# Moving the shifted-row head write of the feed-forward stage (`Y1` column 0) from the Pool queue to the Vector queue, in a pipelined macaron FFN / attention kernel with hand-placed semaphores

A Trainium2 kernel in raw Bass, reviewed for correctness before it was run.

## The reference

~~~python
import numpy as np
import jax
import jax.numpy as jnp
def _softmax(x, axis=-1):
    return jax.nn.softmax(x, axis=axis)
def _gelu(x):
    return jax.nn.gelu(x, approximate=True)
def _silu(x):
    return jax.nn.silu(x)
def _sigmoid(x):
    return jax.nn.sigmoid(x)
def _layernorm(x, axis=-1, eps=1e-05):
    m = jnp.mean(x, axis=axis, keepdims=True)
    v = jnp.var(x, axis=axis, keepdims=True)
    return (x - m) / jnp.sqrt(v + eps)
def _scatter_add(tgt, idx, src, axis=0):
    return tgt.at[idx].add(src)
def _segment_sum(src, seg, n):
    return jax.ops.segment_sum(src, seg, n)
kernel_name = 'mk_macaron_d1_jaxref_r8_60bd49'
def setup_inputs(seed: int=0):
    np.random.seed(seed)
    _w = jnp.asarray
    def _L0_attn_setup():
        import jax, jax.numpy as jnp
        import numpy as np
        D = 128
        key = jax.random.key(seed)
        k0, k1, k2, k3 = jax.random.split(key, 4)
        x = jax.random.normal(k0, (4, 256, D), dtype=jnp.float32)
        Wk = jax.random.normal(k1, (D, D), dtype=jnp.float32) * 0.02
        Wq = jax.random.normal(k2, (D, D), dtype=jnp.float32) * 0.02
        Wv = jax.random.normal(k3, (D, D), dtype=jnp.float32) * 0.02
        return {'x': x, 'Wk': Wk, 'Wq': Wq, 'Wv': Wv}
    _L0_attn_in = _L0_attn_setup()
    def _L0_ffn_setup():
        import jax, jax.numpy as jnp
        import numpy as np
        DIM = 128
        DEPTH = 2
        HEADS = 8
        DIM_HEAD = 64
        WINDOW = 64
        INNER = HEADS * DIM_HEAD
        HID = int(DIM * 4 * 2 / 3)
        B, N = (2, 1024)
        QK_SCALE = 8.0
        def shift_token(t):
            t1, t2 = jnp.split(t, 2, axis=-1)
            t2 = jnp.pad(t2, ((0, 0), (1, 0), (0, 0)))[:, :-1]
            return jnp.concatenate([t1, t2], axis=-1)
        def l2norm(t):
            return t / jnp.clip(jnp.linalg.norm(t, axis=-1, keepdims=True), 1e-12)
        def rotate_half(x):
            x1, x2 = jnp.split(x, 2, axis=-1)
            return jnp.concatenate([-x2, x1], axis=-1)
        def rotary_xpos(q, k):
            n = q.shape[-2]
            half_idx = jnp.arange(0, DIM_HEAD, 2, dtype=jnp.float32)
            inv_freq = 1.0 / 10000.0 ** (half_idx / DIM_HEAD)
            t = jnp.arange(n, dtype=jnp.float32)
            freqs = t[:, None] * inv_freq[None, :]
            freqs = jnp.concatenate([freqs, freqs], axis=-1)
            base = (half_idx + 0.4 * DIM_HEAD) / (1.4 * DIM_HEAD)
            power = (t - n // 2) / float(WINDOW // 2)
            scale = base[None, :] ** power[:, None]
            scale = jnp.concatenate([scale, scale], axis=-1)
            cos, sin = (jnp.cos(freqs), jnp.sin(freqs))
            q = q * cos * scale + rotate_half(q) * sin * scale
            k = k * cos / scale + rotate_half(k) * sin / scale
            return (q, k)
        def local_attention(q, k, v):
            b, h, n, d = q.shape
            w = n // WINDOW
            bq = q.reshape(b, h, w, WINDOW, d) * QK_SCALE
            bk = k.reshape(b, h, w, WINDOW, d)
            bv = v.reshape(b, h, w, WINDOW, d)
            def look_around(t):
                p = jnp.pad(t, ((0, 0), (0, 0), (1, 0), (0, 0), (0, 0)))
                return jnp.concatenate([p[:, :, :w], p[:, :, 1:]], axis=3)
            bk, bv = (look_around(bk), look_around(bv))
            bt = jnp.arange(n).reshape(w, WINDOW)
            btp = jnp.pad(bt, ((1, 0), (0, 0)), constant_values=-1)
            btk = jnp.concatenate([btp[:w], btp[1:]], axis=1)
            sim = jnp.einsum('bhwid,bhwjd->bhwij', bq, bk)
            i = bt[:, :, None]
            j = btk[:, None, :]
            mask = (i < j) | (i > j + WINDOW) | (j == -1)
            sim = jnp.where(mask, -jnp.finfo(sim.dtype).max, sim)
            attn = jax.nn.softmax(sim, axis=-1)
            out = jnp.einsum('bhwij,bhwjd->bhwid', attn, bv)
            return out.reshape(b, h, n, d)
        def _layer(x, wqkv, qs, ksc, wo, lg, lb, w1, b1, w2, b2):
            b, n, _ = x.shape
            h = shift_token(x)
            qkv = h @ wqkv
            q, k, v = jnp.split(qkv, 3, axis=-1)
            to_heads = lambda t: t.reshape(b, n, HEADS, DIM_HEAD).transpose(0, 2, 1, 3)
            q, k, v = (to_heads(q), to_heads(k), to_heads(v))
            q = l2norm(q) * qs
            k = l2norm(k) * ksc
            q, k = rotary_xpos(q, k)
            o = local_attention(q, k, v)
            o = o.transpose(0, 2, 1, 3).reshape(b, n, INNER)
            x = x + o @ wo
            h = shift_token(x)
            mu = h.mean(-1, keepdims=True)
            var = h.var(-1, keepdims=True)
            h = (h - mu) / jnp.sqrt(var + 1e-05) * lg + lb
            h = h @ w1 + b1
            a, g = jnp.split(h, 2, axis=-1)
            h = a * jax.nn.gelu(g, approximate=False)
            x = x + h @ w2 + b2
            return x
        key = jax.random.key(seed)
        ks = jax.random.split(key, 6)
        return {'x': jax.random.normal(ks[0], (B, N, DIM), jnp.float32), 'wqkv': jax.random.normal(ks[1], (DEPTH, DIM, 3 * INNER), jnp.float32) * 0.02, 'q_scale': jnp.ones((DEPTH, DIM_HEAD), jnp.float32), 'k_scale': jnp.ones((DEPTH, DIM_HEAD), jnp.float32), 'wo': jax.random.normal(ks[2], (DEPTH, INNER, DIM), jnp.float32) * 0.02, 'ln_g': jnp.ones((DEPTH, DIM), jnp.float32), 'ln_b': jnp.zeros((DEPTH, DIM), jnp.float32), 'w1': jax.random.normal(ks[3], (DEPTH, DIM, 2 * HID), jnp.float32) * 0.02, 'b1': jnp.zeros((DEPTH, 2 * HID), jnp.float32), 'w2': jax.random.normal(ks[4], (DEPTH, HID, DIM), jnp.float32) * 0.02, 'b2': jnp.zeros((DEPTH, DIM), jnp.float32)}
    _L0_ffn_in = _L0_ffn_setup()
    _d = {'L0_attn_x': _L0_attn_in['x'], 'L0_attn_Wk': _L0_attn_in['Wk'], 'L0_attn_Wq': _L0_attn_in['Wq'], 'L0_attn_Wv': _L0_attn_in['Wv'], 'L0_ffn_wqkv': _L0_ffn_in['wqkv'], 'L0_ffn_q_scale': _L0_ffn_in['q_scale'], 'L0_ffn_k_scale': _L0_ffn_in['k_scale'], 'L0_ffn_wo': _L0_ffn_in['wo'], 'L0_ffn_ln_g': _L0_ffn_in['ln_g'], 'L0_ffn_ln_b': _L0_ffn_in['ln_b'], 'L0_ffn_w1': _L0_ffn_in['w1'], 'L0_ffn_b1': _L0_ffn_in['b1'], 'L0_ffn_w2': _L0_ffn_in['w2'], 'L0_ffn_b2': _L0_ffn_in['b2']}
    _x0 = _d['L0_attn_x']
    _d['L0_attn_x'] = jax.random.normal(jax.random.fold_in(jax.random.key(seed), 1), (8, 1024, 128), dtype=_x0.dtype)
    del _x0
    return _d
def reference(L0_attn_x, L0_attn_Wk, L0_attn_Wq, L0_attn_Wv, L0_ffn_wqkv, L0_ffn_q_scale, L0_ffn_k_scale, L0_ffn_wo, L0_ffn_ln_g, L0_ffn_ln_b, L0_ffn_w1, L0_ffn_b1, L0_ffn_w2, L0_ffn_b2):
    def _L0_attn_ref(x, Wk, Wq, Wv):
        import jax, jax.numpy as jnp
        import numpy as np
        D = 128
        K = x @ Wk
        Q = x @ Wq
        V = x @ Wv
        N = Q.shape[-2]
        d = K.shape[-1]
        scores = jnp.einsum('bnd,bmd->bnm', Q, K) / jnp.sqrt(jnp.float32(d))
        causal = jnp.tril(jnp.ones((N, N), dtype=bool))
        scores = jnp.where(causal[None, :, :], scores, -jnp.inf)
        attn = jax.nn.softmax(scores, axis=-1)
        return attn @ V
    def _L0_ffn_ref(x, wqkv, q_scale, k_scale, wo, ln_g, ln_b, w1, b1, w2, b2):
        import jax, jax.numpy as jnp
        import numpy as np
        DIM = 128
        DEPTH = 2
        HEADS = 8
        DIM_HEAD = 64
        WINDOW = 64
        INNER = HEADS * DIM_HEAD
        HID = int(DIM * 4 * 2 / 3)
        B, N = (2, 1024)
        QK_SCALE = 8.0
        def shift_token(t):
            t1, t2 = jnp.split(t, 2, axis=-1)
            t2 = jnp.pad(t2, ((0, 0), (1, 0), (0, 0)))[:, :-1]
            return jnp.concatenate([t1, t2], axis=-1)
        def l2norm(t):
            return t / jnp.clip(jnp.linalg.norm(t, axis=-1, keepdims=True), 1e-12)
        def rotate_half(x):
            x1, x2 = jnp.split(x, 2, axis=-1)
            return jnp.concatenate([-x2, x1], axis=-1)
        def rotary_xpos(q, k):
            n = q.shape[-2]
            half_idx = jnp.arange(0, DIM_HEAD, 2, dtype=jnp.float32)
            inv_freq = 1.0 / 10000.0 ** (half_idx / DIM_HEAD)
            t = jnp.arange(n, dtype=jnp.float32)
            freqs = t[:, None] * inv_freq[None, :]
            freqs = jnp.concatenate([freqs, freqs], axis=-1)
            base = (half_idx + 0.4 * DIM_HEAD) / (1.4 * DIM_HEAD)
            power = (t - n // 2) / float(WINDOW // 2)
            scale = base[None, :] ** power[:, None]
            scale = jnp.concatenate([scale, scale], axis=-1)
            cos, sin = (jnp.cos(freqs), jnp.sin(freqs))
            q = q * cos * scale + rotate_half(q) * sin * scale
            k = k * cos / scale + rotate_half(k) * sin / scale
            return (q, k)
        def local_attention(q, k, v):
            b, h, n, d = q.shape
            w = n // WINDOW
            bq = q.reshape(b, h, w, WINDOW, d) * QK_SCALE
            bk = k.reshape(b, h, w, WINDOW, d)
            bv = v.reshape(b, h, w, WINDOW, d)
            def look_around(t):
                p = jnp.pad(t, ((0, 0), (0, 0), (1, 0), (0, 0), (0, 0)))
                return jnp.concatenate([p[:, :, :w], p[:, :, 1:]], axis=3)
            bk, bv = (look_around(bk), look_around(bv))
            bt = jnp.arange(n).reshape(w, WINDOW)
            btp = jnp.pad(bt, ((1, 0), (0, 0)), constant_values=-1)
            btk = jnp.concatenate([btp[:w], btp[1:]], axis=1)
            sim = jnp.einsum('bhwid,bhwjd->bhwij', bq, bk)
            i = bt[:, :, None]
            j = btk[:, None, :]
            mask = (i < j) | (i > j + WINDOW) | (j == -1)
            sim = jnp.where(mask, -jnp.finfo(sim.dtype).max, sim)
            attn = jax.nn.softmax(sim, axis=-1)
            out = jnp.einsum('bhwij,bhwjd->bhwid', attn, bv)
            return out.reshape(b, h, n, d)
        def _layer(x, wqkv, qs, ksc, wo, lg, lb, w1, b1, w2, b2):
            b, n, _ = x.shape
            h = shift_token(x)
            qkv = h @ wqkv
            q, k, v = jnp.split(qkv, 3, axis=-1)
            to_heads = lambda t: t.reshape(b, n, HEADS, DIM_HEAD).transpose(0, 2, 1, 3)
            q, k, v = (to_heads(q), to_heads(k), to_heads(v))
            q = l2norm(q) * qs
            k = l2norm(k) * ksc
            q, k = rotary_xpos(q, k)
            o = local_attention(q, k, v)
            o = o.transpose(0, 2, 1, 3).reshape(b, n, INNER)
            x = x + o @ wo
            h = shift_token(x)
            mu = h.mean(-1, keepdims=True)
            var = h.var(-1, keepdims=True)
            h = (h - mu) / jnp.sqrt(var + 1e-05) * lg + lb
            h = h @ w1 + b1
            a, g = jnp.split(h, 2, axis=-1)
            h = a * jax.nn.gelu(g, approximate=False)
            x = x + h @ w2 + b2
            return x
        for l in range(DEPTH):
            x = _layer(x, wqkv[l], q_scale[l], k_scale[l], wo[l], ln_g[l], ln_b[l], w1[l], b1[l], w2[l], b2[l])
        return x
    x = L0_attn_x
    x = x + 0.5 * _L0_ffn_ref(_layernorm(x, axis=-1), L0_ffn_wqkv, L0_ffn_q_scale, L0_ffn_k_scale, L0_ffn_wo, L0_ffn_ln_g, L0_ffn_ln_b, L0_ffn_w1, L0_ffn_b1, L0_ffn_w2, L0_ffn_b2)
    x = x + _L0_attn_ref(_layernorm(x, axis=-1), L0_attn_Wk, L0_attn_Wq, L0_attn_Wv)
    x = x + 0.5 * _L0_ffn_ref(_layernorm(x, axis=-1), L0_ffn_wqkv, L0_ffn_q_scale, L0_ffn_k_scale, L0_ffn_wo, L0_ffn_ln_g, L0_ffn_ln_b, L0_ffn_w1, L0_ffn_b1, L0_ffn_w2, L0_ffn_b2)
    return x
_drawn_inputs = setup_inputs
def setup_inputs(seed=0):
    import zlib
    import numpy as np
    out = dict(_drawn_inputs(seed))
    spreads = {'L0_ffn_q_scale': (1.0, 0.6),
     'L0_ffn_k_scale': (1.0, 0.6),
     'L0_ffn_ln_g': (1.0, 0.6),
     'L0_ffn_ln_b': (0.0, 0.8),
     'L0_ffn_b1': (0.0, 0.8),
     'L0_ffn_b2': (0.0, 0.1)}
    factors = {'L0_attn_Wk': 8.0,
     'L0_attn_Wq': 8.0,
     'L0_attn_Wv': 3.794,
     'L0_ffn_wqkv': 3.327,
     'L0_ffn_wo': 3.308,
     'L0_ffn_w1': 5.301,
     'L0_ffn_w2': 5.221}
    for name, (base, spread) in spreads.items():
        noise = np.random.default_rng([zlib.crc32(name.encode()), seed]).standard_normal(out[name].shape)
        drawn = base * np.exp(spread * noise) if base else spread * noise
        out[name] = jnp.asarray(drawn.astype(out[name].dtype))
    for name, factor in factors.items():
        out[name] = (out[name] * factor).astype(out[name].dtype)
    return out
~~~

## The kernel before

This version failed with a data race:

~~~text
RaceCondition: Serialization hazard (Pool instruction with Q7 core 4 writing SBUF partitions 64-79 then Pool instruction with Q7 core 0 writing SBUF partitions 64-79): the earlier instruction is Pool instruction #43 and engine Pool is only synchronized with Pool instructions through #40 when the current instruction issues; two Q7 cores both reading, or both writing, the same 16 SBUF partitions at the same time can corrupt data and hang the Pool engine (seen on trn2 hardware). Make the Pool engine wait for the earlier instruction's completion before it issues the current one.
Earlier instruction:
I-23880 :  PL TensorTensor wait:S[rot_sin]>=9 out=[dt.float32@T1_set+1024:[[1536, 128], [1, 512]]] in=[dt.float32@T1_set+1024:[[1536, 128], [1, 512]], dt.float32@T2_set:[[1024, 128], [1, 512]]] op=AluOpType.add  update:S[rot_add]++1
Current instruction:
I-23881 :  PL Memset out=[dt.float32@Y1_set+33024:[[516, 64], [1, 1]]] mode=Const constant=0  update:S[y1_head]++1
~~~

~~~python
import numpy as np
import concourse.bass as bass
from concourse import mybir
F32 = mybir.dt.float32
BF16 = mybir.dt.bfloat16
ALU = mybir.AluOpType
ACT = mybir.ActivationFunctionType
AX = mybir.AxisListType
NBATCH, SEQ, DIM = 8, 1024, 128
DEPTH, HEADS, DH, WIN = 2, 8, 64, 64
INNER = HEADS * DH
HID = 341
NPAIR = HEADS // 2
HS = [128, 128, HID - 256]
CH = 256
TPC = CH // 128
WPC = CH // WIN
CPB = SEQ // CH
NCH = NBATCH * CPB
YW = SEQ + 2
NT = NBATCH * SEQ // 128
EPS = 1e-5
ASC = float(1.0 / np.sqrt(np.float32(DIM)))
MASKED = -1e30
C_ID, C_CEN, C_ONE, C_CAU, C_LOC, C_LOC0, C_END = 0, 128, 256, 384, 512, 640, 768
class Queues:
    def __init__(self, nc, ctx):
        self.nc, self.ctx = nc, ctx
        self.items = {e: [] for e in ("tensor", "vector", "scalar", "gpsimd", "sync")}
        self.sems, self.count = {}, {}
    def put(self, engine, fn, waits, sig, inc):
        flat = []
        for w in waits:
            if isinstance(w, (list, tuple)) and not (w and isinstance(w[0], str)):
                flat += [x for x in w if x is not None]
            elif w is not None:
                flat.append(w)
        self.items[engine].append((fn, flat, sig, inc))
        if sig is None:
            return None
        if sig not in self.sems:
            self.sems[sig] = self.ctx.enter_context(self.nc.semaphore(sig))
            self.count[sig] = 0
        self.count[sig] += inc
        return (sig, self.count[sig])
    def pe(self, fn, *waits, sig=None):
        return self.put("tensor", fn, waits, sig, 1)
    def dve(self, fn, *waits, sig=None):
        return self.put("vector", fn, waits, sig, 1)
    def act(self, fn, *waits, sig=None):
        return self.put("scalar", fn, waits, sig, 1)
    def pool(self, fn, *waits, sig=None):
        return self.put("gpsimd", fn, waits, sig, 1)
    def dma(self, fn, *waits, sig=None):
        return self.put("sync", fn, waits, sig, 16)
    def play(self, engine, eng):
        waited = {}
        for fn, waits, sig, inc in self.items[engine]:
            for name, value in waits:
                if waited.get(name, 0) < value:
                    eng.wait_ge(self.sems[name], value)
                    waited[name] = value
            if fn is not None:
                ins = fn(eng)
                if sig is not None:
                    ins.then_inc(self.sems[sig], inc)
def merge(*gens):
    live = [[g, n, 0] for g, n in gens]
    while live:
        live.sort(key=lambda x: (x[2] + 0.5) / x[1])
        item = live[0]
        try:
            next(item[0])
            item[2] += 1
        except StopIteration:
            live.remove(item)
def build_program(nc, a, out, ctx):
    q = Queues(nc, ctx)
    def sb(name, shape, dt=F32):
        return nc.alloc_sbuf_tensor(name, [128] + shape, dt)
    X = sb("X", [NT, 128])
    Y0 = sb("Y0", [NBATCH * YW])
    QB = sb("QB", [2, NPAIR, WPC, 128])
    KT = sb("KT", [2, NPAIR, WIN + CH])
    VP = sb("VP", [2, WPC, INNER])
    OT = sb("OT", [2, NPAIR, CH])
    TAB = sb("TAB", [DEPTH, 4, 8, DH])
    WQKV = sb("WQKV", [DEPTH, 3 * INNER])
    WO = sb("WO", [DEPTH, NPAIR, 128])
    W1 = sb("W1", [DEPTH, 2 * HID])
    W2 = sb("W2", [DEPTH, 3, 128])
    WA = sb("WA", [3, 128])
    CST = sb("CST", [C_END])
    IDB = sb("IDB", [128], BF16)
    MLOC = sb("MLOC", [2, NPAIR, 128], BF16)
    MCAU = sb("MCAU", [128], BF16)
    COLS = sb("COLS", [DEPTH, 16])
    NHALF = sb("NHALF", [16])
    SQ = sb("SQ", [2, INNER])
    T1 = sb("T1", [3, INNER])
    T2 = sb("T2", [2, INNER])
    SS = sb("SS", [2, 16])
    RN = sb("RN", [2, 16])
    P = sb("P", [3, NPAIR, 128])
    PT = sb("PT", [2, NPAIR, 128])
    MX = sb("MX", [3, NPAIR])
    SM = sb("SM", [3, NPAIR])
    RI = sb("RI", [3, NPAIR])
    Y1 = sb("Y1", [2, CH + 2])
    HC = sb("HC", [CH])
    SQL = sb("SQL", [CH])
    RV = sb("RV", [2, 2])
    RB = sb("RB", [TPC, 128])
    HN = sb("HN", [CH])
    G = sb("G", [3, CH])
    H = sb("H", [3, CH])
    YF = sb("YF", [CH])
    ST = sb("ST", [4, 6])
    MV = sb("MV", [4, 2])
    XN = sb("XN", [4, 128])
    PS = nc.alloc_psum_tensor("PS", [128, 8, 512], F32)
    ident = CST[:, C_ID:C_ID + 128]
    center = CST[:, C_CEN:C_CEN + 128]
    ones = CST[:, C_ONE:C_ONE + 1]
    free = [None] * 8
    wreg = VP[:].rearrange("p a b c -> p (a b c)")
    base = wreg[:, 0:4 * 8 * DH].rearrange("p (t m d) -> p t m d", t=4, m=8)
    qk = wreg[:, 2048:2048 + DEPTH * 2 * DH].rearrange("p (l s d) -> p l s d", l=DEPTH, s=2)
    xr = a["L0_attn_x"].rearrange("b (m p) d -> p (b m) d", p=128)
    d_x = [q.dma(lambda e, i=i: e.dma_start(X[:, 8 * i:8 * i + 8, :], xr[:, 8 * i:8 * i + 8, :]), sig=f"load_x{i}")
           for i in range(1)]
    d_c = q.dma(lambda e: e.dma_start(CST[:], a["const"]), sig="load_const")
    q.dma(lambda e: e.dma_start(base, a["table"]), sig="load_scale")
    for l in range(DEPTH):
        for s, n in enumerate(("L0_ffn_q_scale", "L0_ffn_k_scale")):
            d_s = q.dma(lambda e, l=l, s=s, n=n: e.dma_start(qk[:, l, s, :], a[n][l].partition_broadcast(128)),
                        sig="load_scale")
    for l in range(DEPTH):
        q.dma(lambda e, l=l: e.dma_start(WQKV[:, l, :], a["L0_ffn_wqkv"][l]), sig="load_w")
        q.dma(lambda e, l=l: e.dma_start(WO[:, l], a["L0_ffn_wo"][l].rearrange("(n p) m -> p n m", p=128)), sig="load_w")
        q.dma(lambda e, l=l: e.dma_start(W1[:, l, :], a["L0_ffn_w1"][l]), sig="load_w")
        for j in range(3):
            q.dma(lambda e, l=l, j=j: e.dma_start(W2[0:HS[j], l, j, :], a["L0_ffn_w2"][l, 128 * j:128 * j + HS[j], :]),
                  sig="load_w")
            for s in range(2):
                q.dma(lambda e, l=l, j=j, s=s: e.dma_start(
                    COLS[0:HS[j], l, 3 * s + j:3 * s + j + 1],
                    a["L0_ffn_b1"][l, s * HID + 128 * j:s * HID + 128 * j + HS[j]].unsqueeze(1)), sig="load_w")
        for k, n in ((6, "L0_ffn_ln_g"), (7, "L0_ffn_ln_b"), (8, "L0_ffn_b2")):
            q.dma(lambda e, l=l, k=k, n=n: e.dma_start(COLS[:, l, k:k + 1], a[n][l].unsqueeze(1)), sig="load_w")
    for k, n in enumerate(("L0_attn_Wq", "L0_attn_Wk", "L0_attn_Wv")):
        d_w = q.dma(lambda e, k=k, n=n: e.dma_start(WA[:, k, :], a[n]), sig="load_w")
    for i in range(1, 8):
        d_x.append(q.dma(lambda e, i=i: e.dma_start(X[:, 8 * i:8 * i + 8, :], xr[:, 8 * i:8 * i + 8, :]),
                         sig=f"load_x{i}"))
    q.dve(lambda e: e.memset(NHALF[:], -0.5), sig="set")
    q.dve(lambda e: e.memset(QB[:], 0.0), sig="set")
    q.dve(lambda e: e.memset(KT[:], 0.0), sig="set")
    s_set = q.dve(lambda e: e.memset(Y0[64:128, :], 0.0), sig="set")
    q.dve(lambda e: e.tensor_copy(IDB[:], ident), d_c, sig="mask")
    for v, c in ((0, C_LOC), (1, C_LOC0)):
        q.dve(lambda e, v=v, c=c: e.tensor_copy(
            MLOC[:, v], CST[:, c:c + 128].unsqueeze(1).broadcast_to([128, NPAIR, 128])), sig="mask")
    s_mask = q.dve(lambda e: e.tensor_copy(MCAU[:], CST[:, C_CAU:C_CAU + 128]), sig="mask")
    for l in range(DEPTH):
        for t in range(4):
            sc = qk[:, l, t // 2, :].rearrange("p (h d) -> p h d", h=2)
            if t % 2:
                sc = sc[:, ::-1, :]
            sc = sc.unsqueeze(1).broadcast_to([128, 8, 2, 32])
            s_tab = q.dve(lambda e, l=l, t=t, sc=sc: e.tensor_tensor(
                TAB[:, l, t].rearrange("p m (h d) -> p m h d", h=2),
                base[:, t].rearrange("p m (h d) -> p m h d", h=2), sc, ALU.mult), d_s, sig="table")
    b1p = [(l, s, j) for l in range(DEPTH) for s in range(2) for j in range(3)]
    for n, (l, s, j) in enumerate(b1p):
        lo = s * HID + 128 * j
        s_b1m = q.pe(lambda e, l=l, s=s, j=j, lo=lo, n=n: e.matmul(
            PS[0:HS[j], 0, n:n + 1], W1[:, l, lo:lo + HS[j]], COLS[:, l, 7:8], start=True, stop=True),
            d_w, sig="b1_mm")
    for n, (l, s, j) in enumerate(b1p):
        s_b1 = q.dve(lambda e, l=l, s=s, j=j, n=n: e.tensor_tensor(
            COLS[0:HS[j], l, 3 * s + j:3 * s + j + 1], PS[0:HS[j], 0, n:n + 1],
            COLS[0:HS[j], l, 3 * s + j:3 * s + j + 1], ALU.add), s_b1m, d_w, sig="b1_add")
    free[0] = s_b1
    st = {"y0": {}, "x": {}, "qb_free": [s_set, s_set], "kt_free": [s_set, s_set], "vp_free": [s_tab, s_tab],
          "ot_free": [None, None], "y0_read": {}}
    ln = {"n": 0, "xn_free": [None] * 4, "mv_free": [None] * 4}
    def ln_tile(tile, bank, slot):
        k = ln["n"] % 4
        ln["n"] += 1
        xr_ = st["x"].get(tile)
        w = q.dve(lambda e: e.bn_stats(ST[:, k, :], X[:, tile, :]), xr_, d_x[tile // 8], sig="ln_dve")
        w = q.dve(lambda e: e.bn_aggr(MV[:, k, :], ST[:, k, :]), w, ln["mv_free"][k], sig="ln_dve")
        w = q.dve(lambda e: e.tensor_scalar(MV[:, k, 1:2], MV[:, k, 1:2], EPS, None, ALU.add), w, sig="ln_dve")
        w = q.pool(lambda e: e.tensor_tensor(MV[:, k, 1:2], MV[:, k, 1:2], NHALF[:, 0:1], ALU.pow), w, s_set,
                   sig="ln_rstd")
        w = q.dve(lambda e: e.tensor_scalar(XN[:, k, :], X[:, tile, :], MV[:, k, 0:1], MV[:, k, 1:2],
                                            ALU.subtract, ALU.mult), w, ln["xn_free"][k], sig="ln_dve")
        ln["mv_free"][k] = w
        w = q.pe(lambda e: e.transpose(PS[:, bank, slot * 128:slot * 128 + 128], XN[:, k, :], ident),
                 w, d_c, free[bank], sig="ln_turn")
        ln["xn_free"][k] = w
        return w
    def stage_i(c):
        bank = 6 + c % 2
        for i in range(TPC):
            w = ln_tile(c * TPC + i, bank, i)
            yield
        col = (c // CPB) * YW + (c % CPB) * CH
        w1 = q.act(lambda e: e.copy(Y0[0:64, col:col + CH], PS[0:64, bank, 0:CH]), w, s_set, sig="y0_low")
        w2 = q.dve(lambda e: e.tensor_copy(Y0[64:128, col + 1:col + 1 + CH], PS[64:128, bank, 0:CH]), w, s_set,
                   sig="y0_high")
        st["y0"][c] = (w1, w2)
        free[bank] = (w1, w2)
        yield
    aring = {"n": 0, "sq": [None] * 2, "t1": [None] * 3, "t2": [None] * 2, "rn": [None] * 2, "k": 0}
    def abank():
        b = aring["n"] % 3
        aring["n"] += 1
        return b
    def stage_a(l, c):
        s = c % 2
        col = (c // CPB) * YW + (c % CPB) * CH
        first = c % CPB == 0
        ready = []
        for n in (c, c - 1):
            if n >= 0:
                ready += st["y0"][n]
        kt_w, qb_w, vp_w = [], [], []
        prev_k = st.get("kt_w")
        if first:
            if l >= 0:
                kt_w.append(q.pool(lambda e: e.memset(KT[:, s, :, 0:WIN], 0.0), st["kt_free"][s], s_set, sig="k_head"))
        else:
            kt_w.append(q.pool(lambda e: e.tensor_copy(KT[:, s, :, 0:WIN], KT[:, 1 - s, :, CH:CH + WIN]),
                               st["kt_free"][s], *prev_k, sig="k_head"))
        def tile(i):
            m = (c % CPB) * TPC + i
            hT = Y0[:, col + 128 * i:col + 128 * i + 128]
            r = aring["k"] % 2
            aring["k"] += 1
            t1s, banks, sums = {}, {}, []
            for x in range(2):
                b = banks[x] = abank()
                pj = q.pe(lambda e, b=b, x=x: e.matmul(PS[:, b, :], hT, WQKV[:, l, x * INNER:(x + 1) * INNER],
                                                       start=True, stop=True), free[b], *ready, d_w, sig="proj")
                k = aring.setdefault("nsq", 0) % 2
                aring["nsq"] += 1
                w = q.act(lambda e, b=b, k=k: e.activation(SQ[:, k, :], PS[:, b, :], ACT.Square),
                          pj, aring["sq"][k], sig="square")
                w = q.dve(lambda e, k=k, x=x: e.tensor_reduce(
                    SS[:, r, 8 * x:8 * x + 8], SQ[:, k, :].rearrange("p (h d) -> p h d", h=HEADS), AX.X, ALU.add),
                    w, aring["rn"][r], sig="sumsq")
                aring["sq"][k] = w
                sums.append(w)
                k = aring.setdefault("nt", 0) % 3
                k2 = aring["nt"] % 2
                aring["nt"] += 1
                tc = TAB[:, l, 2 * x, m, :].unsqueeze(1).broadcast_to([128, HEADS, DH])
                ts = TAB[:, l, 2 * x + 1, m, :].rearrange("p (t d) -> p t d", t=2).unsqueeze(1).broadcast_to(
                    [128, HEADS, 2, 32])
                w1 = q.dve(lambda e, b=b, k=k, tc=tc: e.tensor_tensor(
                    T1[:, k, :].rearrange("p (h d) -> p h d", h=HEADS),
                    PS[:, b, :].rearrange("p (h d) -> p h d", h=HEADS), tc, ALU.mult),
                    pj, s_tab, aring["t1"][k], sig="rot_cos")
                w2 = q.dve(lambda e, b=b, k=k2, ts=ts: e.tensor_tensor(
                    T2[:, k, :].rearrange("p (h t d) -> p h t d", h=HEADS, t=2),
                    PS[:, b, :].rearrange("p (h t d) -> p h t d", h=HEADS, t=2)[:, :, ::-1, :], ts, ALU.mult),
                    pj, s_tab, aring["t2"][k2], sig="rot_sin")
                free[b] = (w2, aring["sq"][(aring["nsq"] - 1) % 2])
                w = q.pool(lambda e, k=k, k2=k2: e.tensor_tensor(T1[:, k, :], T1[:, k, :], T2[:, k2, :], ALU.add),
                           w1, w2, sig="rot_add")
                aring["t2"][k2] = w
                t1s[x] = (k, w)
                yield
            b = abank()
            pj = q.pe(lambda e, b=b: e.matmul(PS[:, b, :], hT, WQKV[:, l, 2 * INNER:], start=True, stop=True),
                      free[b], sig="proj")
            if i == TPC - 1:
                st["y0_read"][c] = pj
            wv = q.act(lambda e, b=b, i=i: e.copy(VP[:, s, 2 * i + 1, :], PS[:, b, :]),
                       pj, st["vp_free"][s], st.get(("vp_dma", s)), sig="v_copy")
            free[b] = wv
            vp_w.append(wv)
            w = q.dve(lambda e, r=r: e.tensor_scalar(SS[:, r, :], SS[:, r, :], 1e-24, None, ALU.max), *sums,
                      sig="norm_max")
            w = q.pool(lambda e, r=r: e.tensor_tensor(RN[:, r, :], SS[:, r, :], NHALF[:], ALU.pow), w, s_set,
                       sig="norm_pow")
            aring["rn"][r] = w
            for x in range(2):
                k, wt = t1s[x]
                t1s[x] = (k, q.pool(lambda e, k=k, x=x, r=r: e.tensor_tensor(
                    T1[:, k, :].rearrange("p (h d) -> p h d", h=HEADS),
                    T1[:, k, :].rearrange("p (h d) -> p h d", h=HEADS),
                    RN[:, r, 8 * x:8 * x + 8].unsqueeze(2).broadcast_to([128, HEADS, DH]), ALU.mult), wt, w,
                    sig="norm_mul"))
            yield
            for x in range(2):
                k, wt = t1s[x]
                b = abank()
                for p in range(NPAIR):
                    tr = q.pe(lambda e, b=b, p=p, k=k: e.transpose(
                        PS[:, b, 128 * p:128 * p + 128], T1[:, k, 128 * p:128 * p + 128], ident),
                        free[b], wt, d_c, sig="qk_turn")
                aring["t1"][k] = tr
                src = PS[:, b, :].rearrange("p (n w i) -> p n w i", n=NPAIR, w=2)
                if x == 0:
                    wa = q.act(lambda e, src=src, i=i: e.copy(QB[0:64, s, :, 2 * i:2 * i + 2, 0:64], src[0:64]),
                               tr, st["qb_free"][s], sig="q_even")
                    wd = q.dve(lambda e, src=src, i=i: e.tensor_copy(QB[64:128, s, :, 2 * i:2 * i + 2, 64:128],
                                                                     src[64:128]), tr, st["qb_free"][s], sig="q_odd")
                    qb_w.extend([wa, wd])
                    free[b] = (wa, wd)
                else:
                    wk = q.act(lambda e, b=b, i=i: e.copy(
                        KT[:, s, :, WIN + 128 * i:WIN + 128 * i + 128],
                        PS[:, b, :].rearrange("p (n t) -> p n t", n=NPAIR)), tr, st["kt_free"][s], s_set, sig="k_copy")
                    kt_w.append(wk)
                    free[b] = wk
                yield
        for i in range(TPC):
            yield from tile(i)
        d1 = q.dma(lambda e: e.dma_start(VP[64:128, s, 0::2, :], VP[0:64, s, 1::2, :]), *vp_w, sig="v_shift")
        d2 = q.dma(lambda e: e.dma_start(VP[0:64, s, 2::2, :], VP[64:128, s, 1:WPC - 1:2, :]), sig="v_shift")
        if first:
            w = q.pool(lambda e: e.memset(VP[0:64, s, 0, :], 0.0), st["vp_free"][s], st.get(("vp_dma", s)),
                       sig="v_zero")
            st[("vp_dma", 1 - s)] = None
        else:
            w = None
            d2 = q.dma(lambda e: e.dma_start(VP[0:64, s, 0, :], VP[64:128, 1 - s, WPC - 1, :]), sig="v_shift")
            st[("vp_dma", 1 - s)] = d2
        st["kt_w"] = kt_w
        st[("a", c)] = (kt_w + qb_w + vp_w + [d2, w])
        yield
    bring = {"n": 0, "g": 0, "p": [None] * 3, "pt": [None] * 2, "bank": [3, 4, 5]}
    def bbank():
        b = 3 + bring["n"] % 3
        bring["n"] += 1
        return b
    def stage_b(c):
        s = c % 2
        ready = st[("a", c)]
        ot_w = []
        def scores(w):
            g = bring["g"] % 3
            bring["g"] += 1
            b = bbank()
            v = 1 if (c % CPB == 0 and w == 0) else 0
            q.pe(lambda e: e.matmul(PS[:, b, :], IDB[:], MLOC[:, v].rearrange("p n k -> p (n k)"), start=True,
                                    stop=True), free[b], s_mask)
            for p in range(NPAIR):
                mm = q.pe(lambda e, p=p: e.matmul(PS[:, b, 128 * p:128 * p + 128], QB[:, s, p, w, :],
                                                  KT[:, s, p, w * WIN:w * WIN + 128], start=False,
                                                  stop=True, skip_group_check=True), *ready, sig="scores")
            mx = q.dve(lambda e: e.tensor_reduce(MX[:, g, :], PS[:, b, :].rearrange("p (n k) -> p n k", n=NPAIR),
                                                 AX.X, ALU.max, negate=True), mm, bring["p"][g], sig="row_max")
            for p in range(NPAIR):
                ex = q.act(lambda e, p=p: e.activation(P[:, g, p, :], PS[:, b, 128 * p:128 * p + 128], ACT.Exp,
                                                       bias=MX[:, g, p:p + 1], accum_out=SM[:, g, p:p + 1]),
                           mx, bring["p"][g], sig="exp")
            free[b] = ex
            ri = q.dve(lambda e: e.reciprocal(RI[:, g, :], SM[:, g, :]), ex, sig="row_inv")
            sc = q.pool(lambda e: e.tensor_tensor(P[:, g], P[:, g],
                                                  RI[:, g, :].unsqueeze(2).broadcast_to([128, NPAIR, 128]),
                                                  ALU.mult), ri, sig="p_scale")
            return g, sc
        def values(w, g, sc):
            k = w % 2
            b = bbank()
            for p in range(NPAIR):
                tr = q.pe(lambda e, p=p: e.transpose(PS[:, b, 128 * p:128 * p + 128], P[:, g, p, :], ident),
                          free[b], sc, sig="p_turn")
            bring["p"][g] = tr
            cp = q.dve(lambda e: e.tensor_copy(PT[:, k].rearrange("p n k -> p (n k)"), PS[:, b, :]), tr,
                       bring["pt"][k], sig="p_copy")
            free[b] = cp
            yield
            b2 = bbank()
            for p in range(NPAIR):
                pv = q.pe(lambda e, p=p: e.matmul(PS[:, b2, 128 * p:128 * p + 128],
                                                       VP[:, s, w, 128 * p:128 * p + 128], PT[:, k, p, :],
                                                       start=True, stop=True), free[b2], cp, sig="pv")
            bring["pt"][k] = pv
            src = PS[:, b2, :].rearrange("p (n k) -> p n k", n=NPAIR)
            o1 = q.act(lambda e: e.copy(OT[0:64, s, :, WIN * w:WIN * w + WIN], src[0:64, :, 0:64]), pv,
                       st["ot_free"][s], sig="o_even")
            o2 = q.dve(lambda e: e.tensor_copy(OT[64:128, s, :, WIN * w:WIN * w + WIN], src[64:128, :, 64:128]), pv,
                       st["ot_free"][s], sig="o_odd")
            ot_w.extend([o1, o2])
            free[b2] = (o1, o2)
            st["pv"] = pv
            yield
        nxt = scores(0)
        yield
        for w in range(WPC):
            cur = nxt
            if w + 1 < WPC:
                nxt = scores(w + 1)
                yield
            yield from values(w, *cur)
        st["qb_free"][s] = st["kt_free"][s] = st["vp_free"][s] = st["pv"]
        st[("b", c)] = ot_w[-2:]
    cr = {"y1": [None] * 2}
    def stage_c(l, c, last):
        s = c % 2
        col = (c // CPB) * YW + (c % CPB) * CH
        first = c % CPB == 0
        for p in range(NPAIR):
            mm = q.pe(lambda e, p=p: e.matmul(PS[:, 6, 0:CH], WO[:, l, p, :], OT[:, s, p, :], start=(p == 0),
                                              stop=(p == NPAIR - 1)), free[6], *st[("b", c)], sig="wo")
        st["ot_free"][s] = mm
        yd = list(st["y0"][c])
        if first:
            h = q.pool(lambda e: e.memset(Y1[64:128, s, 0:1], 0.0), cr["y1"][s], sig="y1_head")
        else:
            h = q.pool(lambda e: e.tensor_copy(Y1[64:128, s, 0:1], Y1[64:128, 1 - s, CH:CH + 1]), cr["y1"][s],
                       cr["y1_w"], sig="y1_head")
        q.dve(lambda e: e.tensor_tensor(Y1[0:64, s, 0:CH], PS[0:64, 6, 0:CH], Y0[0:64, col:col + CH], ALU.add),
              mm, *yd, cr["y1"][s], sig="y1")
        y1 = q.dve(lambda e: e.tensor_tensor(Y1[64:128, s, 1:CH + 1], PS[64:128, 6, 0:CH],
                                             Y0[64:128, col + 1:col + 1 + CH], ALU.add), mm, sig="y1")
        cr["y1_w"] = y1
        free[6] = y1
        yield
        ce = q.pe(lambda e: e.matmul(PS[:, 7, 0:CH], center, Y1[:, s, 0:CH], start=True, stop=True), free[7], y1, h,
                  sig="center")
        w = q.act(lambda e: e.activation(SQL[:], PS[:, 7, 0:CH], ACT.Square), ce, cr.get("sql"), sig="sq_c")
        yield
        for i in range(TPC):
            v = q.pe(lambda e, i=i: e.matmul(PS[:, 6, i:i + 1], SQL[:, 128 * i:128 * i + 128], ones, start=True,
                                             stop=True), w, free[6], sig="var")
        cr["sql"] = v
        w = q.dve(lambda e: e.tensor_scalar(RV[:, 0, :], PS[:, 6, 0:TPC], EPS, None, ALU.add), v, cr.get("rv"),
                  sig="var_eps")
        free[6] = w
        w = q.pool(lambda e: e.tensor_tensor(RV[:, 1, :], RV[:, 0, :], NHALF[:, 0:TPC], ALU.pow), w, sig="rstd")
        cr["rv"] = w
        rb = q.pool(lambda e: e.tensor_copy(RB[:], RV[:, 1, :].unsqueeze(2).broadcast_to([128, TPC, 128])), w,
                    cr.get("rb"), sig="rstd_row")
        yield
        for i in range(TPC):
            bc = q.pe(lambda e, i=i: e.matmul(PS[:, 6, 128 * i:128 * i + 128], RB[:, i, :], ident, start=True,
                                              stop=True), rb, free[6], sig="rstd_all")
        cr["rb"] = bc
        w = q.act(lambda e: e.copy(HC[:], PS[:, 6, 0:CH]), bc, cr.get("hc"), sig="rstd_copy")
        free[6] = w
        hn = q.dve(lambda e: e.scalar_tensor_tensor(HN[:], PS[:, 7, 0:CH], COLS[:, l, 6:7], HC[:], ALU.mult,
                                                    ALU.mult), w, cr.get("hn"), sig="hn")
        cr["hc"] = hn
        free[7] = hn
        yield
        def up(bank, off, part, j, *w):
            lo = part * HID + 128 * j
            return q.pe(lambda e: e.matmul(PS[0:HS[j], bank, off:off + CH], W1[:, l, lo:lo + HS[j]], HN[:],
                                           start=True, stop=True), hn, free[bank], *w, sig="w1")
        up(6, 0, 1, 0)
        g1 = up(6, CH, 1, 1)
        up(7, 0, 1, 2)
        g2 = up(7, CH, 0, 2)
        yield
        for j, (bank, off, w) in enumerate(((6, 0, g1), (6, CH, g1), (7, 0, g2))):
            ge = q.act(lambda e, j=j, bank=bank, off=off: e.activation(
                G[0:HS[j], j, :], PS[0:HS[j], bank, off:off + CH], ACT.Gelu, bias=COLS[0:HS[j], l, 3 + j:4 + j]),
                w, s_b1, cr.get("g"), sig="gelu")
        free[6] = ge
        yield
        up(6, 0, 0, 0)
        a1 = up(6, CH, 0, 1)
        cr["hn"] = a1
        for j, (bank, off, w) in enumerate(((6, 0, a1), (6, CH, a1), (7, CH, g2))):
            hw = q.dve(lambda e, j=j, bank=bank, off=off: e.scalar_tensor_tensor(
                H[0:HS[j], j, :], PS[0:HS[j], bank, off:off + CH], COLS[0:HS[j], l, j:j + 1], G[0:HS[j], j, :],
                ALU.add, ALU.mult), w, ge, cr.get("h"), sig="glu")
        cr["g"] = hw
        free[6] = free[7] = hw
        yield
        for j in range(3):
            mm = q.pe(lambda e, j=j: e.matmul(PS[:, 7, 0:CH], W2[0:HS[j], l, j, :], H[0:HS[j], j, :],
                                              start=(j == 0), stop=(j == 2)), hw, free[7], sig="w2")
        cr["h"] = mm
        b2 = COLS[:, l, 8:9]
        if not last:
            rd = [st["y0_read"].get(c + 1), st["y0_read"].get(c)] if c + 1 < NCH else [st["y0_read"].get(c)]
            q.dve(lambda e: e.scalar_tensor_tensor(Y0[0:64, col:col + CH], PS[0:64, 7, 0:CH], b2[0:64],
                                                   Y1[0:64, s, 0:CH], ALU.add, ALU.add), mm, *rd, sig="y0_new")
            y = q.dve(lambda e: e.scalar_tensor_tensor(Y0[64:128, col + 1:col + 1 + CH], PS[64:128, 7, 0:CH],
                                                       b2[64:128], Y1[64:128, s, 1:CH + 1], ALU.add, ALU.add),
                      mm, cr["y1_w"], sig="y0_new")
            st["y0"][c] = (y,)
            st["y0n"] = y
            cr["y1"][s] = y
            free[7] = y
            yield
            return
        q.dve(lambda e: e.scalar_tensor_tensor(YF[0:64, :], PS[0:64, 7, 0:CH], b2[0:64], Y1[0:64, s, 0:CH],
                                               ALU.add, ALU.add), mm, cr.get("yf"), sig="y_last")
        y = q.dve(lambda e: e.scalar_tensor_tensor(YF[64:128, :], PS[64:128, 7, 0:CH], b2[64:128],
                                                   Y1[64:128, s, 1:CH + 1], ALU.add, ALU.add), mm, cr["y1_w"],
                  sig="y_last")
        cr["y1"][s] = y
        free[7] = y
        yield
        for i in range(TPC):
            t = q.pe(lambda e, i=i: e.transpose(PS[:, 6, 128 * i:128 * i + 128], YF[:, 128 * i:128 * i + 128],
                                                ident), y, free[6], sig="y_turn")
        cr["yf"] = t
        xs = X[:, c * TPC:(c + 1) * TPC, :]
        x = q.dve(lambda e: e.scalar_tensor_tensor(xs, PS[:, 6, 0:CH].rearrange("p (t d) -> p t d", t=TPC), 0.5, xs,
                                                   ALU.mult, ALU.add), t, sig="x_new")
        free[6] = x
        for i in range(TPC):
            st["x"][c * TPC + i] = x
        yield
    def ffn(final):
        def seq(gs):
            for g in gs:
                yield from g
        steps = [(l, c) for l in range(DEPTH) for c in range(NCH)]
        for c in range(2):
            merge((stage_i(c), 3))
        n = len(steps)
        for t in range(n + 2):
            gens = []
            if t < n:
                gens.append((stage_a(*steps[t]), 5 * TPC + 1))
            if 1 <= t <= n:
                gens.append((stage_b(steps[t - 1][1]), 4 * WPC))
            if t >= 2:
                l, c = steps[t - 2]
                gens.append((stage_c(l, c, l == DEPTH - 1), 10))
            if t + 2 < NCH:
                gens.append((stage_i(t + 2), 3))
            merge(*gens)
            if final and t >= 2 and steps[t - 2][0] == DEPTH - 1 and (steps[t - 2][1] + 1) % CPB == 0:
                b = steps[t - 2][1] // CPB
                q.dma(lambda e, b=b: e.dma_start(outr[:, 8 * b:8 * b + 8, :], X[:, 8 * b:8 * b + 8, :]),
                      st["x"][8 * b + 7], sig="store")
    outr = out.rearrange("b (m p) d -> p (b m) d", p=128)
    big = QB[:].rearrange("p a b c d -> p (a b c d)")
    HT = [Y0[:, 0:SEQ], Y0[:, SEQ:2 * SEQ]]
    QT = [Y0[:, 2 * SEQ:3 * SEQ], Y0[:, 3 * SEQ:4 * SEQ]]
    KF = [Y0[:, 4 * SEQ:5 * SEQ], Y0[:, 5 * SEQ:6 * SEQ]]
    VF = [Y0[:, 6 * SEQ:7 * SEQ], Y0[:, 7 * SEQ:8 * SEQ]]
    PF = [big[:, k * SEQ:(k + 1) * SEQ] for k in range(2)]
    PTF = [big[:, (2 + k) * SEQ:(3 + k) * SEQ] for k in range(2)]
    mm_ = {"s": [None] * 2, "p": [None] * 2, "pt": [None] * 2, "n": 0, "pb": 0}
    def att_in(b):
        s = b % 2
        for h in range(2):
            for i in range(4):
                w = ln_tile(8 * b + 4 * h + i, 6, i)
                yield
            ht = q.act(lambda e, h=h: e.copy(HT[s][:, 512 * h:512 * h + 512], PS[:, 6, :]), w, mm_["s"][s],
                       sig="ht")
            free[6] = ht
            for x, dst in ((0, QT), (1, KF)):
                p = q.pe(lambda e, h=h, x=x: e.matmul(PS[:, 7, :], WA[:, x, :], HT[s][:, 512 * h:512 * h + 512],
                                                      start=True, stop=True), ht, free[7], d_w, sig="att_proj")
                free[7] = q.act(lambda e, h=h, dst=dst: e.copy(dst[s][:, 512 * h:512 * h + 512], PS[:, 7, :]), p,
                                mm_["s"][s], sig="att_qkv")
                yield
            for i in range(4):
                p = q.pe(lambda e, h=h, i=i: e.matmul(PS[:, 7, 128 * i:128 * i + 128],
                                                      HT[s][:, 512 * h + 128 * i:512 * h + 128 * i + 128],
                                                      WA[:, 2, :], start=True, stop=True), free[7], sig="att_proj")
            w = free[7] = q.act(lambda e, h=h: e.copy(VF[s][:, 512 * h:512 * h + 512], PS[:, 7, :]), p, mm_["s"][s],
                                sig="att_qkv")
            yield
        st[("m", b)] = w
    def att(b):
        s = b % 2
        ready = st[("m", b)]
        def scores(i):
            k = mm_["n"] % 2
            mm_["n"] += 1
            nk = 128 * (i + 1)
            for o in range(0, nk, 512):
                bank = 2 * k + o // 512
                n = min(512, nk - o)
                diag = o + n == nk
                if diag:
                    q.pe(lambda e, n=n, bank=bank: e.matmul(PS[:, bank, n - 128:n], IDB[:], MCAU[:], start=True,
                                                            stop=True), s_mask, free[bank])
                mm = q.pe(lambda e, o=o, n=n, bank=bank, diag=diag: e.matmul(
                    PS[:, bank, 0:n], QT[s][:, 128 * i:128 * i + 128], KF[s][:, o:o + n], start=not diag,
                    stop=True, skip_group_check=True), ready, free[bank], sig="att_s")
            src = PS[:, 2 * k:2 * k + 2, :].rearrange("p b k -> p (b k)")[:, 0:nk]
            mx = q.dve(lambda e: e.tensor_reduce(MX[:, k, 0:1], src, AX.X, ALU.max, negate=True), mm, mm_["p"][k],
                       sig="att_max")
            mx = q.dve(lambda e: e.tensor_scalar(MX[:, k, 1:2], MX[:, k, 0:1], ASC, None, ALU.mult), mx,
                       sig="att_max")
            ex = q.act(lambda e: e.activation(PF[k][:, 0:nk], src, ACT.Exp, bias=MX[:, k, 1:2], scale=ASC,
                                              accum_out=SM[:, k, 0:1]), mx, mm_["p"][k], sig="att_exp")
            free[2 * k] = free[2 * k + 1] = ex
            ri = q.dve(lambda e: e.reciprocal(RI[:, k, 0:1], SM[:, k, 0:1]), ex, mm_.get(("ri", k)), sig="att_inv")
            return k, ex, ri
        def values(i, k, ex, ri):
            for o in range(0, i + 1, 4):
                n = min(4, i + 1 - o)
                for j in range(n):
                    tr = q.pe(lambda e, o=o, j=j: e.transpose(PS[:, 4, 128 * j:128 * j + 128],
                                                              PF[k][:, 128 * (o + j):128 * (o + j) + 128], ident),
                              ex, free[4], sig="att_turn")
                free[4] = q.dve(lambda e, o=o, n=n: e.tensor_copy(PTF[k][:, 128 * o:128 * (o + n)],
                                                                  PS[:, 4, 0:128 * n]), tr, mm_["pt"][k],
                                sig="att_pt")
                yield
            mm_["p"][k] = tr
            cp = free[4]
            for j in range(i + 1):
                pv = q.pe(lambda e, j=j: e.matmul(PS[:, 5, 0:128], PTF[k][:, 128 * j:128 * j + 128],
                                                  VF[s][:, 128 * j:128 * j + 128], start=(j == 0), stop=(j == i)),
                          cp, free[5], sig="att_pv")
            mm_["pt"][k] = pv
            t = 8 * b + i
            x = q.dve(lambda e: e.scalar_tensor_tensor(X[:, t, :], PS[:, 5, 0:128], RI[:, k, 0:1], X[:, t, :],
                                                       ALU.mult, ALU.add), pv, ri, sig="att_x")
            free[5] = x
            mm_[("ri", k)] = x
            st["x"][t] = x
            yield
            mm_["s"][s] = pv
        nxt = scores(0)
        yield
        for i in range(8):
            cur = nxt
            if i + 1 < 8:
                nxt = scores(i + 1)
                yield
            yield from values(i, *cur)
    def barrier(*names):
        for e in ("tensor", "vector", "scalar", "gpsimd", "sync"):
            q.put(e, None, [(n, q.count[n]) for n in names], None, 1)
    ffn(False)
    barrier("x_new", "y_turn", "pv", "w2")
    merge((att_in(0), 14))
    for b in range(NBATCH):
        gens = [(att(b), 28)]
        if b + 1 < NBATCH:
            gens.append((att_in(b + 1), 14))
        merge(*gens)
    barrier("att_x", "att_pv", "att_turn", "att_proj")
    s1 = q.dve(lambda e: e.memset(QB[:], 0.0), sig="set2")
    s2 = q.dve(lambda e: e.memset(Y0[64:128, :], 0.0), sig="set2")
    barrier("set2")
    ffn(True)
    q.dma(None, ("store", q.count["store"]))
    block = ctx.enter_context(nc.Block())
    @block.sync
    def _(e):
        q.play("sync", e)
    @block.scalar
    def _(e):
        q.play("scalar", e)
    @block.vector
    def _(e):
        q.play("vector", e)
    @block.gpsimd
    def _(e):
        q.play("gpsimd", e)
    @block.tensor
    def _(e):
        q.play("tensor", e)
_INS = ['L0_attn_x', 'L0_attn_Wk', 'L0_attn_Wq', 'L0_attn_Wv', 'L0_ffn_wqkv', 'L0_ffn_q_scale', 'L0_ffn_k_scale',
        'L0_ffn_wo', 'L0_ffn_ln_g', 'L0_ffn_ln_b', 'L0_ffn_w1', 'L0_ffn_b1', 'L0_ffn_w2', 'L0_ffn_b2']
def _tables():
    f = np.float32
    half = np.arange(0, DH, 2, dtype=f)
    inv = (f(1.0) / (f(10000.0) ** (half / f(DH)))).astype(f)
    t = np.arange(SEQ, dtype=f)
    fr = t[:, None] * inv[None, :]
    fr = np.concatenate([fr, fr], -1)
    bs = ((half + f(0.4 * DH)) / f(1.4 * DH)).astype(f)
    pw = ((t - f(SEQ // 2)) / f(WIN // 2)).astype(f)
    sc = (bs[None, :] ** pw[:, None]).astype(f)
    sc = np.concatenate([sc, sc], -1)
    cos, sin = np.cos(fr).astype(f), np.sin(fr).astype(f)
    sg = np.where(np.arange(DH) < DH // 2, f(-1), f(1))[None, :]
    tabs = [f(8) * cos * sc, f(8) * sin * sc * sg, cos / sc, sin / sc * sg]
    tabs = np.stack(tabs).astype(f).reshape(4, 8, 128, DH)
    return np.ascontiguousarray(tabs.transpose(2, 0, 1, 3))
def _consts():
    c = np.zeros((128, C_END), np.float32)
    p = np.arange(128)
    c[:, C_ID:C_ID + 128] = np.eye(128)
    c[:, C_CEN:C_CEN + 128] = np.eye(128) - 1.0 / 128
    c[:, C_ONE:C_ONE + 128] = 1.0 / 128
    c[:, C_CAU:C_CAU + 128] = np.where(p[None, :] <= p[:, None], 0.0, MASKED)
    i = (p % 64)[:, None]
    ok = (p[None, :] >= i) & (p[None, :] <= i + 64)
    c[:, C_LOC:C_LOC + 128] = np.where(ok, 0.0, MASKED)
    c[:, C_LOC0:C_LOC0 + 128] = np.where(ok & (p[None, :] >= 64), 0.0, MASKED)
    return c
def kernel(**inputs):
    from contextlib import ExitStack
    import concourse.bacc as _bacc
    from concourse.bass_utils import run_bass_kernel_spmd as _run
    nc = _bacc.Bacc("TRN2", target_bir_lowering=False, num_devices=1)
    arrays, args = {}, {}
    feeds = {n: np.ascontiguousarray(inputs[n]) for n in _INS}
    feeds["table"], feeds["const"] = _tables(), _consts()
    for name, v in feeds.items():
        arrays[f"in_{name}_dram"] = v
        args[name] = nc.dram_tensor(f"in_{name}_dram", v.shape, mybir.dt.from_np(v.dtype), kind="ExternalInput").ap()
    out = nc.dram_tensor("out_0_dram", (NBATCH, SEQ, DIM), F32, kind="ExternalOutput").ap()
    with ExitStack() as ctx:
        build_program(nc, args, out, ctx)
    r = _run(nc, [arrays], core_ids=[0])
    return r.results[0]["out_0_dram"]
~~~

## The change

The earlier version wrote column 0 of `Y1[64:128]` on Pool. That instruction starts at partition 64, so it made Pool core 0 write partitions that another core was still writing for the preceding full-width instruction. This version issues the memset and the one-column carry copy on the Vector engine, which already produces the rest of `Y1`. The waits and the `y1_head` semaphore stay as they were, so the centring matmul still waits for both the head column and the body.

~~~diff
--- before.py
+++ after.py
@@ -411,11 +411,11 @@
                                               stop=(p == NPAIR - 1)), free[6], *st[("b", c)], sig="wo")
         st["ot_free"][s] = mm
         yd = list(st["y0"][c])
         if first:
-            h = q.pool(lambda e: e.memset(Y1[64:128, s, 0:1], 0.0), cr["y1"][s], sig="y1_head")
+            h = q.dve(lambda e: e.memset(Y1[64:128, s, 0:1], 0.0), cr["y1"][s], sig="y1_head")
         else:
-            h = q.pool(lambda e: e.tensor_copy(Y1[64:128, s, 0:1], Y1[64:128, 1 - s, CH:CH + 1]), cr["y1"][s],
+            h = q.dve(lambda e: e.tensor_copy(Y1[64:128, s, 0:1], Y1[64:128, 1 - s, CH:CH + 1]), cr["y1"][s],
                        cr["y1_w"], sig="y1_head")
         q.dve(lambda e: e.tensor_tensor(Y1[0:64, s, 0:CH], PS[0:64, 6, 0:CH], Y0[0:64, col:col + CH], ALU.add),
               mm, *yd, cr["y1"][s], sig="y1")
         y1 = q.dve(lambda e: e.tensor_tensor(Y1[64:128, s, 1:CH + 1], PS[64:128, 6, 0:CH],
~~~

## The check

The check is the build for the chip, then a run in the instruction-level simulator with its race detector on. The run must end, and the outputs must be finite and agree with the reference within bounds. The ways it can end:

A. it passes
B. a data race: two accesses to the same memory (SBUF, PSUM or DRAM) that nothing orders, a PSUM bank conflict among them
C. a semaphore race: a wait that different increments can meet, or an increment or clear that is not ordered with a wait and can change what the wait sees
D. deadlock or hang: instructions wait on each other for ever, whether the build finds the cycle, the simulator stops, or the run times out
E. NaN or inf turns up in an output or on the way
F. wrong values: finite, but they differ from the reference by more than the check allows
G. a read of memory that was never written or still holds another tile's data, or an access out of bounds
H. the build refuses the kernel: no space, an operand or instruction that the hardware rules do not allow, or a check of the builder such as low-precision accumulation
I. the chip stops the program with an error

## The review, before the run

**The edit itself.**
- `h` now runs on Vector. Its waits, `cr["y1"][s]` and `cr["y1_w"]`, are both earlier Vector increments, so no cycle arises.
- Only Vector increments `y1_head`, and `ce` waits on `y1, h`.
- The carry copy reads `Y1[64:128, 1 - s, CH:CH + 1]` after `y1_w` of the previous chunk. The next write of that column follows it in Vector order, and also through `ce` and `wo`.
- `center` reads columns 0:256. The low half is written at 0:256 and the high half at 0 and 1:257, so nothing read is unwritten.
- The remaining Pool instructions all start at partition 0 (`VP[0:64, s, 0, :]` included). The reported core overlap cannot recur.

**Other items found safe.**
- `v_shift` is shared by several DMAs. `v_copy` of the next chunk follows the earlier shift, through `vp_dma`. After a first chunk it follows through PE order instead, because `scores(0)` is emitted first in each round (key 0.5/16) and waits on `ready`.
- `KT` tail: the `k_head` read is in `kt_w`, which `scores` waits on before later PE work leads to `k_copy`.
- `Y0` rewrite waits on `y0_read` of c and c+1.
- `QB` and `Y0[64:128]` are zeroed again after attention, between barriers.
- Waits name only counts already emitted, so no deadlock is expected.
- Vector operands share start quadrants.

**Least trusted: PSUM banks 6 and 7 in `ffn`.** `stage_c` uses both banks. `stage_i` uses `bank = 6 + c % 2`. Both run in one `merge` for every t from 2 to 29. `free[bank]` records only the last release emitted, and a bank that is held across a `yield` is not marked as held.

The merge keys are (done+0.5)/n:
- `stage_c` (n=10): 0.05 `wo`/`y1`, 0.15 `center`, 0.25 `var`, 0.35 `rstd_all`/`hn`, 0.45 `up` ×4, 0.55 `gelu`, 0.65 `up`/`glu`, 0.75 `w2`.
- `stage_i` (n=3): 0.167 tile 0, 0.5 tile 1, 0.833 copy out.

Round t=2 runs `stage_c(0, 0)` beside `stage_i(4)`, which uses bank 6:
- At 0.167, tile 0 is transposed into `PS[:, 6, 0:128]`. At 0.25 the `var` matmuls overwrite columns 0 and 1, and at 0.35 `rstd_all` overwrites 0:256. The transposed tile is lost before anything copies it out.
- At 0.45, `up(6, 0, 1, 0)` fills bank 6 columns 0:256.
- At 0.5, tile 1 is transposed into `PS[:, 6, 128:256]`, waiting on `free[6]`. That is still `rstd_copy`, because `gelu` has not been emitted yet.
- At 0.55, ScalarE `gelu` j=0 reads `PS[0:128, 6, 0:256]` and waits on `g1`, the `w1` count before that transpose.

Nothing orders the PE transpose against the ScalarE read: PE does not wait on `gelu`, and `gelu` does not wait on that `ln_turn`. The bytes overlap at columns 128:256. The Trainium skill's "PSUM — Partial Sum Buffer" page also makes two engines on one bank and quadrant an error by itself.

At 0.833, `y0_low` reads bank 6 waiting only on `ln_turn`. The second set of `up` matmuls, emitted at 0.65, wrote the same columns, so this read is unordered as well.

Round t=3 uses bank 7. Its tile 0 transpose lands between `center` and the `hn` read of that bank, with `free[7]` still naming a release from the previous chunk.

The earlier report stopped at the first `y1_head`, at the start of the first `stage_c`. The simulator had therefore not reached these bank reuses. Even without a detector, chunk 4 of `Y0` would be garbage.

**Numerics.** LayerNorm centring, beta folded into `b1`, the masks (-1e30), and the l2 norm clamp (1e-24 on the squared sum) look right.

Chances: A 3%, B 89%, C 1%, D 1%, E 1%, F 3%, G 1%, H 1%, I 0%.

Forecast: B

## The result

The version failed with a data race.

~~~text
PsumBankConflict: PSUM bank conflict (core 0): PE WRITE(PS) and the earlier Activation READ(PS) both use PSUM bank 6, partitions 0-31, and nothing orders them: the earlier instruction is Activation instruction #72 and engine PE is only synchronized with Activation instructions through #70. Two engines may not access one 2048-byte PSUM bank within the same 32-partition quadrant at the same time, reads included and whether or not their bytes overlap (here partitions 0-127 on Activation and 0-127 on PE): the bank is one single-ported RAM per partition and the hardware does not arbitrate. On trn2 the NEFF runs to completion and NRT reports TRAINIUM_NC_ERROR_TYPE_PSUM_COLLISION (NRT_EXEC_COMPLETED_WITH_ERR, code 1004), a colliding read can return corrupted data and a colliding Activation or DVE write is mostly dropped; measured for every pairing of a PE write, an Activation read or write and a DVE read or write in one block, clean across quadrants and across banks. Order the two with a semaphore wait, or put them on different banks. (neuron-cc's scheduler fences such pairs, in a pass concourse does not run; Tile serializes the accesses to each PSUM bank.)
Prior Instruction I-871 : ACT Activation out=[dt.float32@G_set+256:[[768, 128], [1, 256]]] in=[dt.float32@PS_set+3328:[[4096, 128], [1, 256]], dt.float32@COLS_set+4:[[32, 128], [1, 1]], 1, 0] func=ActivationFunctionType.Gelu  update:S[gelu]++1
Current Instruction I-30194 :  PE Matmult wait:S[ln_dve]>=40 out=[dt.float32@PS_set+3200:[[4096, 128], [1, 128]]] in=[dt.float32@CST_set:[[768, 128], [1, 128]], dt.float32@XN_set+128:[[512, 128], [1, 128]]] start_tensor_calc=True stop_tensor_calc=True is_transpose=True tile_size=(128, 128) tile_position=(0, 0)  update:S[ln_turn]++1
~~~

## The repair

A later version passed the same check. Against the failing version:

~~~diff
--- before.py
+++ after.py
@@ -185,11 +185,10 @@
     st = {"y0": {}, "x": {}, "qb_free": [s_set, s_set], "kt_free": [s_set, s_set], "vp_free": [s_tab, s_tab],
           "ot_free": [None, None], "y0_read": {}}
     ln = {"n": 0, "xn_free": [None] * 4, "mv_free": [None] * 4}
-    def ln_tile(tile, bank, slot):
+    def ln_rows(tile):
         k = ln["n"] % 4
         ln["n"] += 1
-        xr_ = st["x"].get(tile)
-        w = q.dve(lambda e: e.bn_stats(ST[:, k, :], X[:, tile, :]), xr_, d_x[tile // 8], sig="ln_dve")
+        w = q.dve(lambda e: e.bn_stats(ST[:, k, :], X[:, tile, :]), st["x"].get(tile), d_x[tile // 8], sig="ln_dve")
         w = q.dve(lambda e: e.bn_aggr(MV[:, k, :], ST[:, k, :]), w, ln["mv_free"][k], sig="ln_dve")
         w = q.dve(lambda e: e.tensor_scalar(MV[:, k, 1:2], MV[:, k, 1:2], EPS, None, ALU.add), w, sig="ln_dve")
         w = q.pool(lambda e: e.tensor_tensor(MV[:, k, 1:2], MV[:, k, 1:2], NHALF[:, 0:1], ALU.pow), w, s_set,
@@ -197,15 +196,20 @@
         w = q.dve(lambda e: e.tensor_scalar(XN[:, k, :], X[:, tile, :], MV[:, k, 0:1], MV[:, k, 1:2],
                                             ALU.subtract, ALU.mult), w, ln["xn_free"][k], sig="ln_dve")
         ln["mv_free"][k] = w
+        return k, w
+    def ln_turn(k, w, bank, slot):
         w = q.pe(lambda e: e.transpose(PS[:, bank, slot * 128:slot * 128 + 128], XN[:, k, :], ident),
                  w, d_c, free[bank], sig="ln_turn")
         ln["xn_free"][k] = w
         return w
     def stage_i(c):
-        bank = 6 + c % 2
+        rows = []
         for i in range(TPC):
-            w = ln_tile(c * TPC + i, bank, i)
+            rows.append(ln_rows(c * TPC + i))
             yield
+        bank = abank()
+        for i in range(TPC):
+            w = ln_turn(*rows[i], bank, i)
         col = (c // CPB) * YW + (c % CPB) * CH
         w1 = q.act(lambda e: e.copy(Y0[0:64, col:col + CH], PS[0:64, bank, 0:CH]), w, s_set, sig="y0_low")
         w2 = q.dve(lambda e: e.tensor_copy(Y0[64:128, col + 1:col + 1 + CH], PS[64:128, bank, 0:CH]), w, s_set,
@@ -248,6 +252,7 @@
                 aring["nsq"] += 1
                 w = q.act(lambda e, b=b, k=k: e.activation(SQ[:, k, :], PS[:, b, :], ACT.Square),
                           pj, aring["sq"][k], sig="square")
+                squared = w
                 w = q.dve(lambda e, k=k, x=x: e.tensor_reduce(
                     SS[:, r, 8 * x:8 * x + 8], SQ[:, k, :].rearrange("p (h d) -> p h d", h=HEADS), AX.X, ALU.add),
                     w, aring["rn"][r], sig="sumsq")
@@ -262,12 +267,12 @@
                 w1 = q.dve(lambda e, b=b, k=k, tc=tc: e.tensor_tensor(
                     T1[:, k, :].rearrange("p (h d) -> p h d", h=HEADS),
                     PS[:, b, :].rearrange("p (h d) -> p h d", h=HEADS), tc, ALU.mult),
-                    pj, s_tab, aring["t1"][k], sig="rot_cos")
+                    pj, squared, s_tab, aring["t1"][k], sig="rot_cos")
                 w2 = q.dve(lambda e, b=b, k=k2, ts=ts: e.tensor_tensor(
                     T2[:, k, :].rearrange("p (h t d) -> p h t d", h=HEADS, t=2),
                     PS[:, b, :].rearrange("p (h t d) -> p h t d", h=HEADS, t=2)[:, :, ::-1, :], ts, ALU.mult),
                     pj, s_tab, aring["t2"][k2], sig="rot_sin")
-                free[b] = (w2, aring["sq"][(aring["nsq"] - 1) % 2])
+                free[b] = w2
                 w = q.pool(lambda e, k=k, k2=k2: e.tensor_tensor(T1[:, k, :], T1[:, k, :], T2[:, k2, :], ALU.add),
                            w1, w2, sig="rot_add")
                 aring["t2"][k2] = w
@@ -549,7 +554,7 @@
         s = b % 2
         for h in range(2):
             for i in range(4):
-                w = ln_tile(8 * b + 4 * h + i, 6, i)
+                w = ln_turn(*ln_rows(8 * b + 4 * h + i), 6, i)
                 yield
             ht = q.act(lambda e, h=h: e.copy(HT[s][:, 512 * h:512 * h + 512], PS[:, 6, :]), w, mm_["s"][s],
                        sig="ht")
~~~

## Which parts matter

Each of these was run through the same check:

- only the part of the repair at lines 251 to 251 (from `w = q.dve(lambda e, k=k, x=x: e.tensor_reduce(`) of the failing version: failed with a data race, as before
- the repair without its part at lines 265 to 265 (from `pj, s_tab, aring["t1"][k], sig="rot_cos")`) of the failing version: passed the check

## Why

**Where the two instructions come from.** The edit touches neither instruction: the same lines stand in the earlier version, whose run the Pool race stopped first. The PE instruction writes `PS_set+3200`. Since 3200 = 6·512 + 128, that is bank 6, slot 1, columns 128:256.
- It waits for `S[ln_dve]>=40`. `ln_tile` adds four `ln_dve` increments per tile, so 40 is the tenth tile, index 9. With TPC = 2 that is `stage_i(4)`, i = 1. The operand `XN_set+128` agrees, because k = 9 % 4 = 1.
- `bank = 6 + c % 2` gives bank 6 for c = 4.

The ScalarE instruction reads `PS_set+3328` = 6·512 + 256, columns 256:512 of the same bank, with bias `COLS_set+4`. That is the `gelu` with l = 0 and j = 1. `stage_i(4)` is merged in round t = 2, and the only `stage_c` there is `stage_c(0, 0, False)`.

**How they come to be unordered.** `merge` emits steps by (done + 0.5)/n. For `stage_c` (n = 10), the first four `up` matmuls come at 0.45 and the `gelu` reads at 0.55. For `stage_i` (n = 3), the slot 1 transpose comes at 0.5, between them.
- The transpose waits on `free[6]`, which is still `rstd_copy`, because `free[6] = ge` has not yet executed in Python.
- `gelu` waits on `g1`, a `w1` count that comes before the transpose in PE order.

So PE does not wait for `gelu`, and `gelu` does not wait for the transpose. PE is synchronized with Activation instructions only through #70, and the read is #72. The columns differ, but the rule covers the whole bank within a quadrant.

**More than a missing wait.** `stage_i` holds a bank across `yield`s without marking it held. In the same round the slot 0 transpose (0.167) is overwritten by `var` (0.25) and `rstd_all` (0.35) before `y0_low` and `y0_high` copy it. Those are PE writes in PE order, so the race detector has nothing to report, but the tile is lost. Making the transpose wait on `gelu` would silence this message and leave wrong data in `Y0` (not run).

**What the repair does.** `ln_tile` is split.
- `ln_rows` does the Vector and Pool work and touches no PSUM. Only this part is spread over `yield`s.
- `stage_i` then takes `bank = abank()`, emits both transposes and both copies, and sets `free[bank]`, all in one step.

Its bank now comes from ring 0–2, shared with `stage_a`. `stage_a` also sets `free[b]` before each `yield` that follows its use of a bank. Banks 6 and 7 are left to `stage_c` during `ffn`. This is a cure, because both the missing order and the overwriting disappear.

**What does not matter.**
- `squared = w` alone failed as before.
- The repair without the `squared` wait on `rot_cos` passed. Vector has already waited for that square in the `sumsq` reduce that precedes `rot_cos`.
- `free[b] = w2` only drops a wait on an earlier Vector instruction, so it cannot be the cure. It was not run alone.
- The `att_in` line adapts the call to the split. There bank 6 has no other user.

**Not settled.** The `ln_rows`/`abank` part was not run by itself. The bank 7 clash in odd rounds was not reached. The message does not say why the j = 1 read is named rather than the j = 0 read emitted just before it.

## On a chip

Yes, it would do harm. The tool message and the Trainium skill's "PSUM — Partial Sum Buffer" page say that a PE write and a ScalarE read meeting in one bank and quadrant raise a collision error (code 1004) and can corrupt the read. Apart from timing, the code overwrites the slot 0 tile before it is copied out, so `Y0` would be wrong on a chip too (from the code, not run there).

## The review in hindsight

The forecast was right and named the mechanism. The deciding step was to compute the `merge` keys and ask what `free[6]` held when the second transpose was emitted: "That is still `rstd_copy`, because `gelu` has not been emitted yet." The message confirms the stage, the slot, the bank and the round. The review worked the case with `gelu` j = 0, while the tool named j = 1 in the same bank.

One claim is wrong: "`y0_low` reads bank 6 waiting only on `ln_turn`", followed by "so this read is unordered as well" against the `up` matmuls of 0.65. The review looked only at that instruction's own waits. ScalarE's queue carries `v_copy` of the second tile at 7.5/11 = 0.68, ahead of `y0_low`. `v_copy` waits on a `proj` matmul emitted after those `up`s, so PE order puts them first. The read is ordered after those writes, and it reads their output in place of the transposed tile.

## What to carry to other kernels

When stages are interleaved by a scheduler that records only the last release of each bank, check that no stage holds a bank across a yield while another stage can take the same bank. List the emission order with numbers, and read what the free marker holds at each acquisition. Ordering between engines is needed per bank and quadrant even where the columns differ. An overwrite by one engine in its own order may give no race report (the PE overwrites gave none here), so check data lifetime separately, and count waits inherited through an engine's own queue before calling an access unordered or a new wait necessary.
